# A change to a kernel

A Trainium2 kernel in raw Bass. Each change is traced through the code before it is run; then its result is given, and at the end why.

## The inputs

From the reference program:

~~~python
kernel_name = 'mk_xattn_seq_d4_seqx_r8_c7eb1f'
~~~

The reference program's inputs, by name, type and shape:

~~~text
x: float32 [4, 256, 256]
ctx_2048: float32 [4, 256, 256]
mask_BxS2_ik0: int32 [4, 256]
mask_1x1xSxS2_fc1: float32 [1, 1, 256, 256]
mask_Bx1xSxS2_ff1: float32 [4, 1, 256, 256]
mask_Bx1xSxS2_ff0: float32 [4, 1, 256, 256]
L0_xattn_q_w: float32 [256, 256]
L0_xattn_q_b: float32 [256]
L0_xattn_kv_w: float32 [256, 512]
L0_xattn_kv_b: float32 [512]
L0_xattn_out_w: float32 [256, 256]
L0_xattn_out_b: float32 [256]
L0_xattn_postnorm_w: float32 [256]
L0_xattn_mlp_w1: float32 [256, 1024]
L0_xattn_mlp_b1: float32 [1024]
L0_xattn_mlp_w2: float32 [1024, 256]
L0_xattn_mlp_b2: float32 [256]
L1_xattn_ln1_scale: float32 [256]
L1_xattn_ln1_offset: float32 [256]
L1_xattn_wq1: float32 [256, 2048]
L1_xattn_bq1: float32 [2048]
L1_xattn_wk1: float32 [256, 2048]
L1_xattn_bk1: float32 [2048]
L1_xattn_wv1: float32 [256, 2048]
L1_xattn_bv1: float32 [2048]
L1_xattn_wo1: float32 [2048, 256]
L1_xattn_bo1: float32 [256]
L1_xattn_bias_k1: float32 [1, 1, 16, 128]
L1_xattn_bias_v1: float32 [1, 1, 16, 128]
L1_xattn_ln2_scale: float32 [256]
L1_xattn_ln2_offset: float32 [256]
L1_xattn_wq2: float32 [256, 2048]
L1_xattn_bq2: float32 [2048]
L1_xattn_wk2: float32 [256, 2048]
L1_xattn_bk2: float32 [2048]
L1_xattn_wv2: float32 [256, 2048]
L1_xattn_bv2: float32 [2048]
L1_xattn_wo2: float32 [2048, 256]
L1_xattn_bo2: float32 [256]
L1_xattn_bias_k2: float32 [1, 1, 16, 128]
L1_xattn_bias_v2: float32 [1, 1, 16, 128]
L1_xattn_ln_mlp_scale: float32 [256]
L1_xattn_ln_mlp_offset: float32 [256]
L1_xattn_w_fc1: float32 [256, 1024]
L1_xattn_b_fc1: float32 [1024]
L1_xattn_w_fc2: float32 [1024, 256]
L1_xattn_b_fc2: float32 [256]
L2_xattn_ln1_s: float32 [256]
L2_xattn_ln1_b: float32 [256]
L2_xattn_w_qkv: float32 [256, 768]
L2_xattn_b_qkv: float32 [768]
L2_xattn_w_ao: float32 [256, 256]
L2_xattn_b_ao: float32 [256]
L2_xattn_ln2_s: float32 [256]
L2_xattn_ln2_b: float32 [256]
L2_xattn_w_q: float32 [256, 256]
L2_xattn_b_q: float32 [256]
L2_xattn_w_kv: float32 [256, 512]
L2_xattn_b_kv: float32 [512]
L2_xattn_w_co: float32 [256, 256]
L2_xattn_b_co: float32 [256]
L2_xattn_ln3_s: float32 [256]
L2_xattn_ln3_b: float32 [256]
L2_xattn_w1: float32 [256, 1024]
L2_xattn_b1: float32 [1024]
L2_xattn_w2: float32 [1024, 256]
L2_xattn_b2: float32 [256]
L3_xattn_Wq: float32 [256, 256]
L3_xattn_bq: float32 [256]
L3_xattn_Wk: float32 [256, 64]
L3_xattn_bk: float32 [64]
L3_xattn_Wv: float32 [256, 64]
L3_xattn_bv: float32 [64]
L3_xattn_Wo: float32 [256, 256]
L3_xattn_bo: float32 [256]
L3_xattn_gamma: float32 [256]
L3_xattn_beta: float32 [256]
~~~

## The kernel

This version passes the check below. Parts that the changes do not touch are left out, as marked.

~~~python
from contextlib import ExitStack
import concourse.bass as bass
from concourse import mybir
ALU = mybir.AluOpType
ACT = mybir.ActivationFunctionType
AX = mybir.AxisListType
F32 = mybir.dt.float32
I32 = mybir.dt.int32
P = 128
B = 4
T = 256
D = 256
KT = D // P
QT = T // P
F = 4 * D
FT = F // P
QUAD = 4
# ... lines 18 to 21 left out
KQ_BANK = [2, 2, 3, 2]
# ... lines 23 to 28 left out
WIDTHS = dict.fromkeys(COLS, KT) | dict.fromkeys(["b10", "b11", "b12"], FT) | {"k3": 1} | dict.fromkeys(
    ["bq1", "bk1", "key1", "bq2", "bk2", "key2"], G1 * H1)
ROWS = ["v0", "o0", "m0", "o1", "o2", "m1", "v2", "o2s", "v2c", "o2c", "m2", "v3", "o3", "gamma", "beta"]
COL_AT = {n: sum(WIDTHS[m] for m in COLS[:i]) for i, n in enumerate(COLS)}
NCOL = sum(WIDTHS.values())
class Tally:
    def __init__(self, base, per):
        self.base, self.per = {n: base.get(n, 1) for n in per}, per
    def at(self, name, turn, k=0):
        return turn * self.per[name] + (self.base[name] + k)
    def since(self, name, turn, k):
# ... lines 40 to 55 stand in the diff
    def unit(self, u):
        b, n = divmod(u, self.units)
# ... lines 58 to 96 stand in the diff
]
def build(nc, a):
    ctx = ExitStack()
    with ctx:
        def sb(name, shape, dt=F32):
            return ctx.enter_context(nc.sbuf_tensor(name, shape, dt))
        sems = {}
        def sem(name):
            if name not in sems:
                sems[name] = ctx.enter_context(nc.semaphore(name))
            return sems[name]
        bank = [ctx.enter_context(nc.psum_tensor(f"bank{i}", [P, 512], F32)) for i in range(8)]
        x_rows = sb("x_rows", [P, B * QT, D])
        y_rows = sb("y_rows", [P, B * QT, D])
        hT = sb("hT", [P, B, KT, T])
        ctxT = sb("ctxT", [P, B, KT, T])
# ... lines 113 to 115 left out
        rows = sb("rows", [P, len(ROWS), D])
        half = sb("half", [P, B * QT])
        w_qkv = [sb(f"w_qkv{i}", [P, 3, KT, D]) for i in range(2)]
        w_o = [sb(f"w_o{i}", [P, 2, D]) for i in range(2)]
        w_m1 = sb("w_m1", [P, KT, F])
        w_m2 = sb("w_m2", [P, FT, D])
        g_qkv = sb("g_qkv", [P, 3, KT, H1 * P])
        g_o = sb("g_o", [P, H1, D])
# ... lines 124 to 130 left out
        v_two = sb("v_two", [P, 2, 4, 2, D])
# ... lines 132 to 134 left out
        oT = sb("oT", [P, 2, 2, T])
# ... lines 136 to 150 left out
        key_out = sb("key_out", [G1 * H1, D])
# ... lines 152 to 162 left out
        def row2(name):
            return rows[:, ROWS.index(name):ROWS.index(name) + 1, :].to_broadcast([P, QT, D])
        base = {}
        def stage(turns, per):
            t = Tally(base, per)
            for n, v in per.items():
                base[n] = base.get(n, 1) + turns * v
            return t
        def small_stage(c):
# ... lines 172 to 178 stand in the diff
        def norm_stage(kind):
            n, turned, final = int(kind != "raw"), int(kind != "last"), int(kind == "last")
            st = stage(1, dict(l_bn=B * n, l_aggr=B * n, l_mv=B * n, l_ms=int(kind == "rms"), l_eps=n, l_rstd=n,
                               l_z=B * n, l_t=B * turned, l_h=B // 2 * turned, l_hv=B // 2 * turned,
                               l_out=B * final, l_store=16 * B * final))
# ... lines 184 to 215 left out
        def end(st, name, turns=B):
# ... lines 217 to 219 left out
        def _(sp):
            def load(dst, src, name):
                sp.dma_start(dst, src).then_inc(sem(name), 16)
# ... lines 223 to 225 left out
            load(hT[:, :, :, :], a["xT"].rearrange("b p k t -> p b k t"), "s_first")
# ... lines 227 to 229 left out
            load(ctxT[:, :, :, :], a["ctxT"].rearrange("b p k t -> p b k t"), "s_ctx")
            load(mask_i[:, :, :].rearrange("p b t -> p (b t)"), a["mask"].to_broadcast([P, B * T]), "s_mask")
            load(rows[:, 0:2, :].rearrange("p r d -> p (r d)"), a["rows"][:, 0:2 * D].to_broadcast([P, 2 * D]), "s_const")
            load(ident[:, :], a["ident"], "s_const")
            load(w_o[0][:, :, :], a["wo_0"], "s_const")
            load(x_rows[:, :, :], a["x"], "s_const")
            load(rows[:, 2:, :].rearrange("p r d -> p (r d)"), a["rows"][:, 2 * D:].to_broadcast([P, (len(ROWS) - 2) * D]), "s_rows")
# ... lines 237 to 239 left out
            def mask_loads(c, before):
                st = S["a" + c.name]
                for b in range(B):
                    if b < 2:
                        sp.wait_ge(sem("a_max"), end(before, "a_max", 1))
                    else:
                        sp.wait_ge(sem("a_max"), st.at("a_max", 0, (b - 1) * c.units))
# ... lines 247 to 279 left out
        def _(pe):
            mm = nc.tensor.matmul
            def norm(name, src=z):
                st = S[name]
                for b in range(B):
                    if src is z:
                        pe.wait_ge(sem("l_z"), st.at("l_z", 0, b + 1))
                    for q in range(QT):
                        for k in range(KT):
                            last = nc.tensor.transpose(bank[b][:, k * T + q * P:k * T + (q + 1) * P],
                                                       src[:, b * QT + q, k * P:(k + 1) * P], ident[:, :])
                    last.then_inc(sem("l_t"), 1)
                pe.wait_ge(sem("l_h"), end(name, "l_h", 1))
                pe.wait_ge(sem("l_hv"), end(name, "l_hv", 1))
            def attention(c):
                st = S["a" + c.name]
                w, wo = w_qkv[c.w], w_o[c.w]
# ... lines 297 to 335 stand in the diff
                            out = bank[u % QUAD][:, part * T:(part + 1) * T] if c.halves == 1 else bank[u % QUAD][:, :]
                            last = mm(out, q_res[at, b % 2, i * c.res + r, q * P:(q + 1) * P],
                                      kT[at, b % 2, i % c.ktiles, 0:c.kv * P], start=True, stop=True)
                            if part == QT // c.halves - 1:
                                last.then_inc(sem("a_scores"), 1)
                def transposes(u):
                    pe.wait_ge(sem("a_exp"), st.at("a_exp", 0, u + 1))
                    if u >= 2:
                        name, count = c.copied(u - 2)
                        pe.wait_ge(sem(name), st.at(name, 0, count))
                    out = bank[4 + u % 2]
                    for n in range(4):
                        t, q = (n, 0) if c.kv == 4 else (n // 2, n % 2)
                        last = nc.tensor.transpose(out[:, n * P:(n + 1) * P],
                                                   probs[:, u % PROBS, q * T + t * P:q * T + (t + 1) * P], ident[:, :])
                    last.then_inc(sem("a_t"), 1)
                def times_v(vq):
                    for u in range(QUAD * vq, QUAD * (vq + 1)):
                        name, count = c.copied(u)
# ... lines 355 to 360 stand in the diff
                        for u in range(QUAD * vq, QUAD * (vq + 1)):
                            b, i, half, r, j = c.unit(u)
                            if c.res == 2:
                                v = v_two[:, b % 2, t, r, i * P + SLOT * j:i * P + SLOT * (j + 1)]
                            else:
                                v = v_four[:, b % 2, t, r, SLOT * (j % 2):SLOT * (j % 2 + 1)]
                            n = 2 * T // c.kv
                            last = mm(bank[6][SLOT * j:SLOT * (j + 1), half * P:half * P + n], v,
                                      pT[:, u % TURNED, t * n:(t + 1) * n], start=(r == 0 and t == 0),
                                      stop=(r == c.res - 1 and t == c.kv - 1), skip_group_check=True)
                    last.then_inc(sem("a_pv"), 1)
                def reciprocals(tile):
                    pe.wait_ge(sem("a_recip"), st.at("a_recip", 0, tile + 1))
                    for q in range(QT):
# ... lines 375 to 412 stand in the diff
                for b in range(B):
                    for f in range(FT + 2):
                        if f < FT:
                            pe.wait_ge(sem("m_gelu"), st.since("m_gelu", b, f - 3))
                            for k in range(KT):
                                last = mm(bank[f % 4][:, 0:T], w_m1[:, k, f * P:(f + 1) * P],
                                          hT[:, b, k, :], start=(k == 0), stop=(k == KT - 1))
                            last.then_inc(sem("m_h"), 1)
                        if f >= 2:
# ... lines 422 to 424 left out
                            for q in range(QT):
                                last = mm(bank[6 + q][:, 0:D], h1T[:, f - 2, q * P:(q + 1) * P],
                                          w_m2[:, f - 2, :], start=(f == 2), stop=(f == FT + 1))
                    last.then_inc(sem("m_y"), 1)
            def wide(j):
                gs, st = S[f"g1{j}"], S[f"b1{j}"]
                for g in range(G1):
                    for b in range(B):
                        u = g * B + b
                        pe.wait_ge(sem("c_qkv"), gs.at("c_qkv", g, 16))
                        def kq(h):
# ... lines 436 to 444 left out
                            for k in range(KT):
                                mm(out[:, 0:T], g_qkv[:, 1, k, h * P:(h + 1) * P], ctxT[:, b, k, :],
                                   start=(k == 0), stop=(k == KT - 1))
                            for k in range(KT):
                                last = mm(out[:, T:2 * T], g_qkv[:, 0, k, h * P:(h + 1) * P], hT[:, b, k, :],
                                          start=(k == 0), stop=(k == KT - 1))
                            last.then_inc(sem("b_proj"), 1)
                        def values(t):
                            if t == 1:
                                pe.wait_ge(sem("b_tout"), st.at("b_tout", u))
                            for k in range(KT):
                                last = mm(bank[V_BANK[t]][:, :], ctxT[:, b, k, t * P:(t + 1) * P], g_qkv[:, 2, k, :],
                                          start=(k == 0), stop=(k == KT - 1))
                            last.then_inc(sem("b_proj"), 1)
                        def scores(h):
                            pe.wait_ge(sem("b_kq"), st.at("b_kq", u, h + 1))
                            for q in range(QT):
                                pe.wait_ge(sem("b_exp"), st.since("b_exp", u, 2 * (h - 1) + q + 1))
                                mm(bank[q][:, 0:K1], qT1[:, h % 2, q * P:(q + 1) * P], kT1[:, h % 2, :],
                                   start=True, stop=True).then_inc(sem("b_scores"), 1)
                        def transposes(h):
                            pe.wait_ge(sem("b_probs"), st.at("b_probs", u, h + 1))
                            pe.wait_ge(sem("b_tout"), st.at("b_tout", u, h))
                            if h == 0:
                                pe.wait_ge(sem("b_v"), st.at("b_v", u, 2))
                            for t in range(QT):
                                for q in range(QT):
                                    last = nc.tensor.transpose(bank[4][:, t * T + q * P:t * T + (q + 1) * P],
                                                               probs1[:, h % 2, q, t * P:(t + 1) * P], ident[:, :])
                            last.then_inc(sem("b_t"), 1)
                        def outputs(h):
                            if h == 0:
                                pe.wait_ge(sem("b_v"), st.at("b_v", u, 2))
                            pe.wait_ge(sem("b_tout"), st.at("b_tout", u, h + 1))
                            pe.wait_ge(sem("b_oout"), st.at("b_oout", u, h))
                            for t in range(QT):
                                last = mm(bank[6][:, 0:T], v1[:, t, h * P:(h + 1) * P], pT1[:, h % 2, t, :],
                                          start=(t == 0), stop=(t == QT - 1))
                            last.then_inc(sem("b_pv"), 1)
                        def project(h):
                            pe.wait_ge(sem("b_oout"), st.at("b_oout", u, h + 1))
                            if h == 0:
                                pe.wait_ge(sem("b_yout"), st.at("b_yout", u))
                                pe.wait_ge(sem("c_keyout"), gs.at("c_keyout", g))
                                pe.wait_ge(sem("c_o"), gs.at("c_o", g, 32))
                            for q in range(QT):
                                last = mm(bank[[5, 7][q]][:, 0:D], oT1[:, h, q * P:(q + 1) * P], g_o[:, h, :],
                                          start=(h == 0), stop=(h == H1 - 1))
                            if h == H1 - 1:
                                last.then_inc(sem("b_y"), 1)
# ... lines 495 to 511 left out
                        outputs(2)
                        transposes(3)
                        project(2)
                        outputs(3)
                        project(3)
                    pe.wait_ge(sem("b_yout"), st.at("b_yout", (g + 1) * B))
                    for h in range(H1):
                        last = mm(bank[7][0:G1 * H1, 0:D], g_key_v[:, h, :], g_o[:, h, :],
                                  start=(h == 0), stop=(h == H1 - 1))
                    last.then_inc(sem("c_key"), 1)
            def learned_key(j):
# ... lines 523 to 530 left out
                for b in range(B):
# ... lines 532 to 535 left out
                    for q in range(QT):
                        last = mm(bank[b][:, q * D:(q + 1) * D], p_keyT[:, (b * QT + q) * P:(b * QT + q + 1) * P],
# ... lines 538 to 562 left out
        def _(act):
            def norm(name, scale=None, offset=None):
                st = S[name]
                for b in range(0, B, 2):
                    act.wait_ge(sem("l_t"), st.at("l_t", 0, b + 1))
                    for k in range(KT):
                        last = nc.scalar.activation(hT[:, b, k, :], bank[b][:, k * T:(k + 1) * T], ACT.Identity,
                                                    bias=col(offset, k) if offset else 0.0,
                                                    scale=col(scale, k) if scale else 1.0)
                    last.then_inc(sem("l_h"), 1)
            def attention(c):
                st = S["a" + c.name]
                def keys(what, b):
                    m = c.use(what, b)
                    act.wait_ge(sem("a_proj"), st.at("a_proj", 0, m + 1))
                    if b >= 2:
                        act.wait_ge(sem("a_scores"), st.at("a_scores", 0, (b - 1) * c.units))
                    src = bank[c.bank_of(m)]
                    if c.kv == 4:
                        i = int(what[1])
                        last = nc.scalar.activation(kT[:, b % 2, i, :], src[:, :], ACT.Identity, bias=col(c.kcol, i))
                    else:
# ... lines 585 to 591 stand in the diff
                    act.wait_ge(sem("a_max"), st.at("a_max", 0, u + 1))
                    if tile >= 2 and u % (c.units // 2) == 0:
                        act.wait_ge(sem("a_recip"), st.at("a_recip", 0, tile - 1))
                    for q in ([half] if c.halves == 2 else range(QT)):
                        s = probs[:, u % PROBS, :] if c.halves == 2 else probs[:, u % PROBS, q * T:(q + 1) * T]
                        k = 0 if c.halves == 2 else q
                        last = nc.scalar.activation(s, s, ACT.Exp, bias=negmax[:, u % PROBS, k:k + 1], scale=-1.0,
                                                    accum_out=sums[:, tile % 2, q, j * c.res + r:j * c.res + r + 1])
                    last.then_inc(sem("a_exp"), 1)
                def turned(u):
                    act.wait_ge(sem("a_t"), st.at("a_t", 0, u + 1))
                    if u >= TURNED:
                        act.wait_ge(sem("a_pv"), st.at("a_pv", 0, (u - TURNED) // QUAD + 1))
                    nc.scalar.activation(pT[:, u % TURNED, :], bank[4 + u % 2][:, :], ACT.Copy).then_inc(sem("a_tout"), 1)
# ... lines 606 to 620 stand in the diff
                st = S[f"m{n}"]
                for b in range(B):
                    act.wait_ge(sem("m_y"), st.at("m_y", b))
                    for f in range(FT):
                        act.wait_ge(sem("m_h"), st.at("m_h", b, f + 1))
                        nc.scalar.activation(h1T[:, f, :], bank[f % 4][:, 0:T], gelu,
                                             bias=col(f"b1{n}", f)).then_inc(sem("m_gelu"), 1)
            def wide(j):
                st = S[f"b1{j}"]
                scale = P ** -0.5
                for g in range(G1):
                    for b in range(B):
                        u = g * B + b
                        def kq(h):
                            act.wait_ge(sem("b_proj"), st.at("b_proj", u, [1, 4, 5, 6][h]))
                            act.wait_ge(sem("b_scores"), st.since("b_scores", u, 2 * (h - 1)))
                            src = bank[KQ_BANK[h]]
                            nc.scalar.activation(kT1[:, h % 2, 0:T], src[:, 0:T], ACT.Identity,
# ... lines 639 to 641 left out
                            nc.scalar.activation(qT1[:, h % 2, :], src[:, T:2 * T], ACT.Identity,
                                                 bias=cols[:, bass.ds(g * H1 + (COL_AT[f"bq{j}"] + h), 1)])\
                                .then_inc(sem("b_kq"), 1)
                        def exps(h):
                            act.wait_ge(sem("b_t"), st.since("b_t", u, h - 1))
                            act.wait_ge(sem("b_negmax"), st.at("b_negmax", u, h + 1))
                            for q in range(QT):
                                nc.scalar.activation(probs1[:, h % 2, q, :], bank[q][:, 0:K1], ACT.Exp,
                                                     bias=stats1[:, h % 2, 1, q:q + 1], scale=scale,
                                                     accum_out=stats1[:, h % 2, 2, q:q + 1]).then_inc(sem("b_exp"), 1)
                        def turned(h):
                            act.wait_ge(sem("b_t"), st.at("b_t", u, h + 1))
                            act.wait_ge(sem("b_pv"), st.since("b_pv", u, h - 1))
                            nc.scalar.activation(pT1[:, h % 2, :, :].rearrange("p t q -> p (t q)"), bank[4][:, :],
                                                 ACT.Copy).then_inc(sem("b_tout"), 1)
                        kq(0)
                        exps(0)
                        kq(1)
                        kq(2)
                        turned(0)
                        exps(1)
                        kq(3)
                        turned(1)
                        exps(2)
                        turned(2)
                        exps(3)
                        turned(3)
# ... lines 669 to 693 left out
        def _(dve):
# ... lines 695 to 709 left out
            def rstd_of(name, kind, eps):
                st = S[name]
                dve.wait_ge(sem("l_mv"), st.at("l_mv", B))
                if kind == "rms":
                    v.tensor_tensor(ms[:, :], mv[:, :, 0], mv[:, :, 0], ALU.mult).then_inc(sem("l_ms"), 1)
# ... lines 715 to 717 left out
                else:
                    v.tensor_scalar(ms[:, :], mv[:, :, 1], eps, None, ALU.add).then_inc(sem("l_eps"), 1)
                dve.wait_ge(sem("l_rstd"), st.at("l_rstd", 0, 1))
            def norm(name, kind, src, eps=0.0, scale=None, offset=None):
# ... lines 722 to 732 left out
                for b in range(1, B, 2):
                    dve.wait_ge(sem("l_t"), st.at("l_t", 0, b + 1))
                    for k in range(KT):
                        turned = bank[b][:, k * T:(k + 1) * T]
# ... lines 737 to 757 left out
            def attention(c, dst, norm_name):
                st = S["a" + c.name]
                def queries(b):
                    m = c.use("q", b)
                    dve.wait_ge(sem("a_proj"), st.at("a_proj", 0, m + 1))
                    if b >= 2:
                        dve.wait_ge(sem("a_scores"), st.at("a_scores", 0, (b - 1) * c.units))
                    src = bank[c.bank_of(m)]
# ... lines 766 to 769 left out
                    last.then_inc(sem("a_pout"), 1)
                def values(what, b):
                    m = c.use(what, b)
                    dve.wait_ge(sem("a_proj"), st.at("a_proj", 0, m + 1))
                    if b >= 2:
                        dve.wait_ge(sem("a_pv"), st.at("a_pv", 0, (b - 1) * c.vqs))
                    t = 2 * int(what[1])
                    n, d = c.vw // SLOT, c.dh
                    to = v_two if c.res == 2 else v_four
                    src = bank[c.bank_of(m)][:, :].rearrange("p (t w) -> p t w", t=2)[:, :, 0:c.vw]
                    src = src.rearrange("p t (s r d) -> p t s r d", s=n, r=c.res)
                    add = row(c.vrow)[:, 0:c.vw].rearrange("p (s r d) -> p s r d", s=n, r=c.res)
                    for r in range(c.res):
                        for x in range(2):
                            out = to[:, b % 2, t + x, r, :].rearrange("p (s r d) -> p s r d", s=n, r=c.res)
                            last = v.tensor_tensor(out[:, :, r, :], src[:, x, :, r, :], add[:, :, r, :], ALU.add)
                    last.then_inc(sem("a_pout"), 1)
                def mask_for(b):
                    return mask_a[:, 0 if c.name == "2" else b % 2, :]
                def times_mask(u):
                    b = c.unit(u)[0]
                    dve.wait_ge(sem("a_scores"), st.at("a_scores", 0, u + 1))
                    if u >= PROBS:
                        dve.wait_ge(sem("a_t"), st.at("a_t", 0, u - PROBS + 1))
                    v.tensor_tensor(probs[:, u % PROBS, :], bank[u % QUAD][:, :],
                                    mask_m[:, 0 if c.name == "2" else b % 2, :], ALU.mult).then_inc(sem("a_masked"), 1)
                def maxima(u):
                    b = c.unit(u)[0]
                    if c.kinds == "mult":
                        dve.wait_ge(sem("a_masked"), st.at("a_masked", 0, u + 1))
                    else:
                        dve.wait_ge(sem("a_scores"), st.at("a_scores", 0, u + 1))
# ... lines 802 to 804 left out
                    src = out if c.kinds == "mult" else bank[u % QUAD][:, :]
                    n = 2 * T // (3 - c.halves)
                    for q in range(3 - c.halves):
                        at = slice(q * n, (q + 1) * n)
                        last = v.tensor_tensor_reduce(out[:, at], src[:, at], mask_for(b)[:, at], -c.scale, HIGHEST,
                                                      ALU.add, ALU.min, negmax[:, u % PROBS, q:q + 1])
                    last.then_inc(sem("a_max"), 1)
                def turned(u):
                    dve.wait_ge(sem("a_t"), st.at("a_t", 0, u + 1))
                    if u >= TURNED:
                        dve.wait_ge(sem("a_pv"), st.at("a_pv", 0, (u - TURNED) // QUAD + 1))
                    v.tensor_copy(pT[:, u % TURNED, :], bank[4 + u % 2][:, :]).then_inc(sem("a_toutv"), 1)
                def invert(tile):
                    n = 4 * c.res
                    dve.wait_ge(sem("a_exp"), st.at("a_exp", 0, (tile + 1) * c.units // 2))
# ... lines 820 to 828 left out
                def outputs(tile):
                    dve.wait_ge(sem("a_rt"), st.at("a_rt", 0, tile + 1))
                    v.tensor_copy(recipT[:, :], bank[6][:, T:2 * T]).then_inc(sem("a_rout"), 1)
                    if tile >= 4:
                        dve.wait_ge(sem("a_proj"), st.at("a_proj", 0, c.use("y", tile // 2 - 2) + 1))
                    dve.wait_ge(sem("a_rout"), st.at("a_rout", 0, tile + 1))
                    v.tensor_tensor(oT[:, tile // 2 % 2, tile % 2, :], bank[6][:, 0:T], recipT[:, :], ALU.mult)\
                        .then_inc(sem("a_oout"), 1)
                def add_outputs(b):
                    dve.wait_ge(sem("a_resid"), st.at("a_resid", 0, b + 1))
                    dve.wait_ge(sem("a_proj"), st.at("a_proj", 0, c.use("y", b) + 1))
                    yb = dst[:, b * QT:(b + 1) * QT, :]
                    v.tensor_tensor(yb, bank[7][:, :].rearrange("p (q d) -> p q d", q=QT), yb, ALU.add)\
                        .then_inc(sem("a_yout"), 1)
                    dve.wait_ge(sem("a_yout"), st.at("a_yout", 0, b + 1))
                    dve.sem_inc(sem("a_pout"), 1)
                    row_stats(norm_name, b, dst)
                queries(0)
                if c.name == "0":
                    dve.wait_ge(sem("s_const"), 64)
# ... lines 849 to 879 stand in the diff
                            values(what, b)
            def mlp(n, norm_name=None):
                st = S[f"m{n}"]
                for b in range(B):
                    xs = x_rows[:, bass.ds(b * QT, QT), :]
                    v.tensor_tensor(xs, xs, row2(f"m{n}"), ALU.add).then_inc(sem("m_resid"), 1)
                    dve.wait_ge(sem("m_resid"), st.at("m_resid", b, 1))
                    dve.wait_ge(sem("m_y"), st.at("m_y", b, 1))
                    for q in range(QT):
                        xq = x_rows[:, b * QT + q, :]
                        last = v.tensor_tensor(xq, bank[6 + q][:, 0:D], xq, ALU.add)
# ... lines 891 to 894 left out
            def wide(j):
                gs, st = S[f"g1{j}"], S[f"b1{j}"]
                v.memset(key_out[:, :], 0.0).then_inc(sem("e_bias"), 1)
                for q in range(B * QT):
                    last = v.tensor_tensor(x_rows[:, q, :], x_rows[:, q, :], row(f"o{j}"), ALU.add)
                last.then_inc(sem("e_bias"), 1)
                dve.wait_ge(sem("e_bias"), 2 * j)
                scale = P ** -0.5
                for g in range(G1):
                    for b in range(B):
                        u = g * B + b
                        def values(t):
# ... lines 907 to 909 left out
                            v.tensor_tensor(v1[:, t, :], bank[V_BANK[t]][:, :], g_bv[:, :], ALU.add).then_inc(sem("b_v"), 1)
                        def maxima(h):
                            for q in range(QT):
                                dve.wait_ge(sem("b_scores"), st.at("b_scores", u, 2 * h + q + 1))
                                v.tensor_reduce(stats1[:, h % 2, 0, q:q + 1], bank[q][:, 0:K1], AX.X,
                                                ALU.max).then_inc(sem("b_rmax"), 1)
                            dve.wait_ge(sem("b_rmax"), st.at("b_rmax", u, 2 * h + 2))
                            v.tensor_scalar(stats1[:, h % 2, 1, :], stats1[:, h % 2, 0, :], -scale, None,
                                            ALU.mult).then_inc(sem("b_negmax"), 1)
                        def normalise(h):
# ... lines 920 to 922 left out
                            for q in range(QT):
                                s = probs1[:, h % 2, q, :]
                                last = v.tensor_scalar(s, s, stats1[:, h % 2, 3, q:q + 1], None, ALU.mult)
# ... lines 926 to 930 left out
                        def outputs(h):
                            dve.wait_ge(sem("b_pv"), st.at("b_pv", u, h + 1))
                            if h == 0:
                                dve.wait_ge(sem("b_y"), st.at("b_y", u))
                            v.tensor_copy(oT1[:, h, :], bank[6][:, 0:T]).then_inc(sem("b_oout"), 1)
                        values(0)
                        values(1)
                        maxima(0)
                        normalise(0)
                        maxima(1)
                        normalise(1)
                        outputs(0)
                        maxima(2)
                        normalise(2)
                        outputs(1)
                        maxima(3)
                        normalise(3)
                        outputs(2)
                        outputs(3)
# ... lines 950 to 955 left out
                    v.tensor_tensor(key_out[:, :], bank[7][0:G1 * H1, 0:D], key_out[:, :],
                                    ALU.add).then_inc(sem("c_keyout"), 1)
            def learned_key(j, norm_name):
# ... lines 959 to 961 left out
                for b in range(B):
                    dve.wait_ge(sem("d_y"), st.at("d_y", 0, b + 1))
                    xs = x_rows[:, b * QT:(b + 1) * QT, :]
                    v.tensor_tensor(xs, bank[b][:, :].rearrange("p (q d) -> p q d", q=QT), xs,
                                    ALU.add).then_inc(sem("d_yout"), 1)
# ... lines 967 to 990 left out
        def _(pool):
# ... lines 992 to 995 left out
            def additive(c, b):
# ... lines 997 to 999 left out
                else:
                    pool.wait_ge(sem(f"a_maskin{b % 2}"), st.at(f"a_maskin{b % 2}", 0, 16 * (b // 2 + 1)))
                    if b >= 2:
                        pool.wait_ge(sem("a_max"), st.at("a_max", 0, (b - 1) * c.units))
# ... lines 1004 to 1008 left out
                ins.then_inc(sem("a_mask"), 1)
            def residual(c, b, dst, after, count):
                st = S["a" + c.name]
                if after:
                    pool.wait_ge(sem(after), count)
                nc.gpsimd.tensor_tensor(dst[:, b * QT:(b + 1) * QT, :], x_rows[:, b * QT:(b + 1) * QT, :], row2(c.orow),
                                        ALU.add).then_inc(sem("a_resid"), 1)
# ... lines 1016 to 1021 left out
            for b in range(B):
                if b >= 2:
                    pool.wait_ge(sem("a_max"), S["a0"].at("a_max", 0, (b - 1) * SMALL[0].units))
                nc.gpsimd.tensor_scalar(mask_a[:, b % 2, 0:T], mask_i[:, b, :], 0.0, BIG, ALU.is_equal, ALU.mult)\
                    .then_inc(sem("a_mask"), 1)
                if b == 0:
                    pool.wait_ge(sem("s_const"), 64)
# ... lines 1029 to 1043 left out
def _layouts(i):
# ... lines 1045 to 1047 left out
    def turned(x):
        return x.reshape(B, T, KT, P).transpose(0, 3, 2, 1)
# ... lines 1050 to 1086 left out
    for j in (1, 2):
# ... lines 1088 to 1091 left out
        kv = np.zeros((G1, P, H1, heads), np.float32)
# ... lines 1093 to 1123 left out
~~~

## The check

Each version is built for the chip and then run in the instruction-level simulator with its race detector on. The run must end, and the outputs must be finite and agree with the reference within bounds. A version can fail by a data race, a semaphore race, a deadlock, NaN or inf, wrong values, a read of memory that it has not written, or a refusal by the build. The simulator fills memory that was never written with NaN and refuses most reads of bytes that still belong to an earlier tile.

## Change 1, to the kernel above

~~~diff
--- before.py
+++ after.py
@@ -40,16 +40,15 @@
         return self.at(name, turn, max(k, 0))
 class Small:
     def __init__(self, name, kv=KT, res=2, kinds="mult", scale=1.0, vrow="", orow="", w=0, self_kv=False,
-                 at_once=2, lag=3, vector_copies=(), source="y"):
+                 vector_copies=()):
         self.name, self.kv, self.res, self.kinds, self.scale = name, kv, res, kinds, scale
         self.vrow, self.orow, self.w, self.self_kv = vrow, orow, w, self_kv
-        self.at_once, self.lag, self.vector_copies = at_once, lag, vector_copies
+        self.vector_copies = vector_copies
         self.qcol, self.kcol, self.dh = "q" + name, "k" + name, SLOT // res
         self.halves = 2 if kv == 4 else 1
         self.tile_vqs = res * self.halves
         self.vqs = 2 * self.tile_vqs
         self.units = QUAD * self.vqs
-        self.steps = self.units // at_once
         self.ktiles = 2 if res == 2 else 1
         self.vw = 256 if res == 2 else 64
         self.uses = self._bank_uses()
@@ -58,39 +57,45 @@
         i, n = divmod(n, QUAD * self.tile_vqs)
         half, n = divmod(n, QUAD * self.res)
         return b, i, half, n // QUAD, n % QUAD
-    def pv_step(self, vq):
-        return 2 * vq + 1 + self.lag + 2 if self.at_once == 2 else vq + self.lag + 1
-    def tile_step(self, tile):
-        return self.pv_step((tile + 1) * self.tile_vqs - 1)
-    def y_step(self, b):
-        return self.tile_step(2 * b + 1) + (2 if self.at_once == 2 else 1)
-    def last_step(self):
-        return self.y_step(B - 1) + 1
+    def pv_slot(self, vq):
+        return QUAD * vq + 3 + TURN_LAG + 2
+    def tile_slot(self, tile):
+        return self.pv_slot((tile + 1) * self.tile_vqs - 1)
+    def y_slot(self, b):
+        return self.tile_slot(2 * b + 1) + 3
+    def last_slot(self):
+        return self.y_slot(B - 1) + 2
     def loads(self):
         return ["q"] + [f"k{i}" for i in range(2 if self.kv == 4 else 1)] + [f"v{i}" for i in range(self.kv // 2)]
-    def projected(self, gs):
-        b, s = divmod(gs, self.steps)
-        at = [0, 1, 5] if self.at_once == 2 else range(len(self.loads()))
+    def projected(self, slot):
+        b, s = divmod(slot, self.units)
+        at = [0, 3, 12] if len(self.loads()) == 3 else [0, 4, 14, 18, 22]
         return [(n, b + 1) for n, x in zip(self.loads(), at) if x == s and b + 1 < B]
     def _bank_uses(self):
         out = [(n, 0) for n in self.loads()]
-        for gs in range(self.last_step() + 1):
-            out += [("y", b) for b in range(B) if self.y_step(b) == gs]
-            out += self.projected(gs)
+        for slot in range(self.last_slot() + 1):
+            out += [("y", b) for b in range(B) if self.y_slot(b) == slot]
+            out += self.projected(slot)
         return out
     def use(self, what, b):
         return self.uses.index((what, b))
     def bank_of(self, m):
         n = len(self.loads())
         return [7, 2, 3, 4, 5][m] if m < n else 7
+    def evacuated(self, what, b):
+        by_scalar = what[0] == "k"
+        mine = sum((w[0] == "k") == by_scalar for w, _ in self.uses[:self.use(what, b) + 1])
+        return ("a_kout" if by_scalar else "a_pout"), mine
     def by_vector(self, u):
         return u % QUAD in self.vector_copies
     def copied(self, u):
         mine = sum(self.by_vector(x) == self.by_vector(u) for x in range(u + 1))
         return ("a_toutv" if self.by_vector(u) else "a_tout"), mine
 SLOT = 32
+TURN_LAG = 5
+COPY_LAG = 3
 SMALL = [
-    Small("0", kv=4, kinds="add", scale=1.0 / 16, vrow="v0", orow="o0", w=0, at_once=4, lag=1, vector_copies=(3,)),
+    Small("0", kv=4, kinds="add", scale=1.0 / 16, vrow="v0", orow="o0", w=0, vector_copies=(3,)),
     Small("2", scale=0.25, vrow="v2", orow="o2s", w=1, self_kv=True),
     Small("2c", scale=0.25, vrow="v2c", orow="o2c", w=0),
     Small("3", res=4, kinds="add", scale=8.0 ** -0.5, vrow="v3", orow="o3", w=1, vector_copies=(3,)),
@@ -172,7 +177,7 @@
             units, tiles, copies = B * c.units, 2 * B, sum(c.by_vector(u) for u in range(B * c.units))
             return stage(1, dict(
                 a_maskin0=32 if c.name in ("2c", "3") else 0, a_maskin1=32 if c.name in ("2c", "3") else 0, a_mask=1 if c.name == "2" else B,
-                a_proj=len(c.uses), a_pout=len(c.uses), a_scores=units,
+                a_proj=len(c.uses), a_kout=sum(w[0] == "k" for w, _ in c.uses), a_pout=sum(w[0] != "k" for w, _ in c.uses), a_scores=units,
                 a_masked=units if c.kinds == "mult" else 0, a_max=units, a_exp=units, a_t=units,
                 a_tout=units - copies, a_toutv=copies, a_pv=B * c.vqs, a_inv=tiles, a_recip=tiles, a_rt=tiles,
                 a_rout=tiles, a_oout=tiles, a_resid=B, a_yout=B))
@@ -297,39 +302,39 @@
                 def keys(b, k, t):
                     src = hT if c.self_kv or t >= QT else ctxT
                     return src[:, b, k, t % QT * P:(t % QT + 1) * P]
-                def project(what, b):
+                def project(what, b, n):
                     m = c.use(what, b)
                     out = bank[c.bank_of(m)]
-                    if m >= len(c.loads()):
-                        pe.wait_ge(sem("a_pout"), st.at("a_pout", 0, m))
+                    if m >= len(c.loads()) and n == 0:
+                        name, count = c.evacuated(*c.uses[m - 1])
+                        pe.wait_ge(sem(name), st.at(name, 0, count))
                     if what == "q":
-                        for i in range(KT):
-                            for k in range(KT):
-                                last = mm(out[:, i * T:(i + 1) * T], w[:, 0, k, i * P:(i + 1) * P],
-                                          hT[:, b, k, :], start=(k == 0), stop=(k == KT - 1))
+                        for k in range(KT):
+                            last = mm(out[:, n * T:(n + 1) * T], w[:, 0, k, n * P:(n + 1) * P],
+                                      hT[:, b, k, :], start=(k == 0), stop=(k == KT - 1))
                     elif what[0] == "k":
-                        if c.name == "0":
+                        if c.name == "0" and b == 0:
                             pe.wait_ge(sem("s_ctx"), 16)
-                        i0 = int(what[1])
-                        for n in range(2 if c.kv == 4 else c.ktiles):
-                            src = [ctxT, hT][n] if c.kv == 4 else hT if c.self_kv else ctxT
-                            i = i0 if c.kv == 4 else n
+                        i = int(what[1]) if c.kv == 4 else n
+                        src = [ctxT, hT][n] if c.kv == 4 else hT if c.self_kv else ctxT
+                        if i < c.ktiles:
                             for k in range(KT):
                                 last = mm(out[:, n * T:(n + 1) * T], w[:, 1, k, i * P:(i + 1) * P],
                                           src[:, b, k, :], start=(k == 0), stop=(k == KT - 1))
+                            if i == c.ktiles - 1 and c.kv != 4:
+                                last.then_inc(sem("a_proj"), 1)
                     else:
-                        for n in range(2):
-                            for k in range(KT):
-                                last = mm(out[:, n * T:n * T + c.vw], keys(b, k, 2 * int(what[1]) + n),
-                                          w[:, 2, k, 0:c.vw], start=(k == 0), stop=(k == KT - 1))
-                    last.then_inc(sem("a_proj"), 1)
-                def scores(gs):
-                    units = range(gs * c.at_once, (gs + 1) * c.at_once)
+                        for k in range(KT):
+                            last = mm(out[:, n * T:n * T + c.vw], keys(b, k, 2 * int(what[1]) + n),
+                                      w[:, 2, k, 0:c.vw], start=(k == 0), stop=(k == KT - 1))
+                    if n == 1 and (what[0] != "k" or c.kv == 4):
+                        last.then_inc(sem("a_proj"), 1)
+                def scores(first):
                     free = "a_masked" if c.kinds == "mult" else "a_max"
-                    if units[-1] >= QUAD:
-                        pe.wait_ge(sem(free), st.at(free, 0, units[-1] - QUAD + 1))
+                    if first >= QUAD:
+                        pe.wait_ge(sem(free), st.at(free, 0, first + 2 - QUAD))
                     for part in range(QT // c.halves):
-                        for u in units:
+                        for u in (first, first + 1):
                             b, i, half, r, j = c.unit(u)
                             at = slice(SLOT * j, SLOT * (j + 1))
                             q = half if c.halves == 2 else part
@@ -355,6 +360,8 @@
                         if u == QUAD * vq + 3 or c.by_vector(u) != c.by_vector(u + 1):
                             pe.wait_ge(sem(name), st.at(name, 0, count))
                     tile, first = divmod(vq, c.tile_vqs)
+                    if vq % c.vqs == 0:
+                        pe.wait_ge(sem("a_pout"), st.at("a_pout", 0, c.evacuated(c.loads()[-1], vq // c.vqs)[1]))
                     if first == 0 and tile > 0:
                         pe.wait_ge(sem("a_oout"), st.at("a_oout", 0, tile))
                     for t in range(c.kv):
@@ -375,38 +382,45 @@
                         last = nc.tensor.transpose(bank[6][:, T + q * P:T + (q + 1) * P], recips[:, tile % 2, q, :],
                                                    ident[:, :])
                     last.then_inc(sem("a_rt"), 1)
-                def outputs(b):
-                    pe.wait_ge(sem("a_pout"), st.at("a_pout", 0, c.use("y", b)))
-                    pe.wait_ge(sem("a_oout"), st.at("a_oout", 0, 2 * b + 2))
-                    for q in range(QT):
-                        for i in range(KT):
-                            last = mm(bank[7][:, q * D:(q + 1) * D], oT[:, b % 2, i, q * P:(q + 1) * P], wo[:, i, :],
-                                      start=(i == 0), stop=(i == KT - 1))
-                    last.then_inc(sem("a_proj"), 1)
+                def outputs(b, q):
+                    if q == 0:
+                        name, count = c.evacuated(*c.uses[c.use("y", b) - 1])
+                        pe.wait_ge(sem(name), st.at(name, 0, count))
+                        pe.wait_ge(sem("a_oout"), st.at("a_oout", 0, 2 * b + 2))
+                    for i in range(KT):
+                        last = mm(bank[7][:, q * D:(q + 1) * D], oT[:, b % 2, i, q * P:(q + 1) * P], wo[:, i, :],
+                                  start=(i == 0), stop=(i == KT - 1))
+                    if q == 1:
+                        last.then_inc(sem("a_proj"), 1)
                 for what in c.loads():
-                    project(what, 0)
-                for gs in range(c.last_step() + 1):
-                    if gs < B * c.steps:
-                        if gs % c.steps == 0:
-                            n = c.use(c.loads()[-1], gs // c.steps) + 1
-                            pe.wait_ge(sem("a_pout"), st.at("a_pout", 0, n))
-                        scores(gs)
-                    if gs == 0 and c.name == "0":
-                        pe.wait_ge(sem("s_const"), 64)
-                    if 0 <= gs - c.lag < B * c.steps:
-                        for u in range((gs - c.lag) * c.at_once, (gs - c.lag + 1) * c.at_once):
-                            transposes(u)
+                    project(what, 0, 0)
+                    project(what, 0, 1)
+                for slot in range(c.last_slot() + 1):
+                    if slot < B * c.units and slot % 2 == 0:
+                        if slot % c.units == 0:
+                            n = [w for w in c.loads() if w[0] == "k"][-1]
+                            pe.wait_ge(sem("a_kout"), st.at("a_kout", 0, c.evacuated(n, slot // c.units)[1]))
+                            pe.wait_ge(sem("a_pout"), st.at("a_pout", 0, c.evacuated("q", slot // c.units)[1]))
+                        scores(slot)
+                    if slot == TURN_LAG:
+                        pe.wait_ge(sem("a_pout"), st.at("a_pout", 0, c.evacuated(c.loads()[-1], 0)[1]))
+                        if c.name == "0":
+                            pe.wait_ge(sem("s_const"), 64)
+                    if 0 <= slot - TURN_LAG < B * c.units:
+                        transposes(slot - TURN_LAG)
                     for vq in range(B * c.vqs):
-                        if c.pv_step(vq) == gs:
+                        if c.pv_slot(vq) == slot:
                             times_v(vq)
                     for tile in range(2 * B):
-                        if c.tile_step(tile) == gs:
+                        if c.tile_slot(tile) == slot:
                             reciprocals(tile)
                     for b in range(B):
-                        if c.y_step(b) == gs:
-                            outputs(b)
-                    for what, b in c.projected(gs):
-                        project(what, b)
+                        for q in range(QT):
+                            if c.y_slot(b) + q == slot:
+                                outputs(b, q)
+                    for n in range(2):
+                        for what, b in c.projected(slot - n) if slot >= n else []:
+                            project(what, b, n)
             def mlp(n):
                 st = S[f"m{n}"]
                 pe.wait_ge(sem("s_wm"), 32 * (n + 1))
@@ -585,7 +599,7 @@
                         for i in range(c.ktiles):
                             last = nc.scalar.activation(kT[:, b % 2, i, 0:T], src[:, i * T:(i + 1) * T], ACT.Identity,
                                                         bias=col(c.kcol, i))
-                    last.then_inc(sem("a_pout"), 1)
+                    last.then_inc(sem("a_kout"), 1)
                 def exps(u):
                     b, i, half, r, j = c.unit(u)
                     tile = 2 * b + i
@@ -606,15 +620,12 @@
                 for what in c.loads():
                     if what[0] == "k":
                         keys(what, 0)
-                for gs in range(B * c.steps + c.lag):
-                    if gs < B * c.steps:
-                        for u in range(gs * c.at_once, (gs + 1) * c.at_once):
-                            exps(u)
-                    if gs >= c.lag:
-                        for u in range((gs - c.lag) * c.at_once, (gs - c.lag + 1) * c.at_once):
-                            if not c.by_vector(u):
-                                turned(u)
-                    for what, b in c.projected(gs):
+                for slot in range(B * c.units + COPY_LAG):
+                    if slot < B * c.units:
+                        exps(slot)
+                    if slot >= COPY_LAG and not c.by_vector(slot - COPY_LAG):
+                        turned(slot - COPY_LAG)
+                    for what, b in c.projected(slot - 1) if slot >= 1 else []:
                         if what[0] == "k":
                             keys(what, b)
             def mlp(n, gelu):
@@ -849,31 +860,30 @@
                 for what in c.loads():
                     if what[0] == "v":
                         values(what, 0)
-                for gs in range(c.last_step() + 1):
+                if c.kinds == "mult":
+                    dve.wait_ge(sem("a_mask"), st.at("a_mask", 0, 1))
+                    times_mask(0)
+                for slot in range(c.last_slot() + 1):
+                    if slot < B * c.units:
+                        b, s = divmod(slot, c.units)
+                        if s == 0 and not (c.kinds == "mult" and b == 0) and c.name != "2":
+                            dve.wait_ge(sem("a_mask"), st.at("a_mask", 0, b + 1))
+                        if c.kinds == "mult" and slot + 1 < B * c.units:
+                            if s == c.units - 1 and c.name != "2":
+                                dve.wait_ge(sem("a_mask"), st.at("a_mask", 0, b + 2))
+                            times_mask(slot + 1)
+                        maxima(slot)
+                    if 0 <= slot - COPY_LAG < B * c.units and c.by_vector(slot - COPY_LAG):
+                        turned(slot - COPY_LAG)
                     for tile in range(2 * B):
-                        if c.tile_step(tile) + 1 == gs:
+                        if c.tile_slot(tile) - 1 == slot:
                             outputs(tile)
-                    if gs < B * c.steps:
-                        if gs % c.steps == 0:
-                            b = gs // c.steps
-                            dve.wait_ge(sem("a_mask"), st.at("a_mask", 0, 1 if c.name == "2" else b + 1))
-                        units = range(gs * c.at_once, (gs + 1) * c.at_once)
-                        if c.kinds == "mult":
-                            for u in units:
-                                times_mask(u)
-                        for u in units:
-                            maxima(u)
-                    if 0 <= gs - c.lag < B * c.steps:
-                        for u in range((gs - c.lag) * c.at_once, (gs - c.lag + 1) * c.at_once):
-                            if c.by_vector(u):
-                                turned(u)
-                    for tile in range(2 * B):
-                        if (tile + 1) * c.steps // 2 == gs:
+                        if (tile + 1) * c.units // 2 + 2 == slot:
                             invert(tile)
                     for b in range(B):
-                        if c.y_step(b) == gs:
+                        if c.y_slot(b) + 1 == slot:
                             add_outputs(b)
-                    for what, b in c.projected(gs):
+                    for what, b in c.projected(slot - 1) if slot >= 1 else []:
                         if what == "q":
                             queries(b)
                         elif what[0] == "v":
~~~

### Trace

1. Hunks, in order.
 - `Small.__init__`, slot functions: step counts become per-unit slots. `pv_slot`, `tile_slot`, `y_slot`, `last_slot`, `projected`, `_bank_uses`, `evacuated`, `TURN_LAG = 5`, `COPY_LAG = 3`.
 - `small_stage`: `a_kout` added; `a_pout` counts only non-k uses.
 - PE `project`/`scores`: projections split into halves `n`; scores two units at a time into banks 0 to 3.
 - `times_v`: new `a_pout` wait before reading V. `outputs(b, q)` split over two slots, bank 7. PE driver loop rewritten.
 - ScalarE: `keys` increments `a_kout`; loop per slot, copies three slots late.
 - VectorE: loop per slot, `times_mask` one unit ahead, `outputs`, `invert`, `add_outputs` moved.

2. Slot numbers. "0": kv 4, halves 2, tile_vqs 4, vqs 8, units 32. `pv_slot` = 4vq+10, `tile_slot` = 16t+22, `y_slot` = 32b+41, which is 9 within the next batch. "2" and "2c": units 16, tile_slot = 8t+14, y_slot = 16b+25, again 9. "3": units 32, same as "0". Projections start at 0, 4, 14, 18, 22 or 0, 3, 12, each finishing a slot later. Outputs take 9 and 10. Does a half-finished projection ever meet an output in bank 7? No: first halves and second halves miss 9 and 10 in both lists. The use order (y, then projected, per slot) equals PE order.

3. Counts of `a_proj`. q, v and kv-4 k increment at `n == 1`. For kv 2, `if i == c.ktiles - 1 and c.kv != 4` increments at n=1 when ktiles is 2 ("2", "2c") and at n=0 when it is 1 ("3"), where n=1 issues nothing and the bottom line skips k. One increment per use, so `m + 1` holds.

4. Evacuation counts. Within the attention stages, VectorE alone raises `a_pout`: `queries`, `values`, and `dve.sem_inc` after its own `a_yout` wait. Within them, ScalarE alone raises `a_kout`. For "0" the sequence is q, v0, v1 = 3 initially, then q1 at VectorE slot 1, v0 at 19, v1 at 23, q2 at 33, y0 at 42. The uses give the same order: q2 at 32, k0 at 36, y0 at 41, k1 at 46. Before y0, PE waits for k0 on `a_kout`; before k1, for y0 on `a_pout`. Every reuse of bank 7 waits on its latest reader.

5. Initial banks. In kv-2 stages v0 sits in bank 3, and PE now waits at slot 0 only for k0 and q. Scores of slot 2 write banks 2 and 3 with no `first >= QUAD` wait. Can they overwrite v0 unread? At slot 0, after scores into banks 0 and 1, `project("q", 1, 0)` has m = 3 and waits for `evacuated("v0", 0)`, a_pout = 2. PE issues in order, so bank 3 is free by slot 2. For "0", v0 and v1 in banks 4 and 5 are covered by the same wait with count 3, and again at `slot == TURN_LAG`.

6. Score banks. `st.at(free, 0, first + 2 - QUAD)`: for first = 4, two units freed, banks 0 and 1; for first = 30, 28 units, banks 2 and 3 last used by 26 and 27. Exact. Transposes wait for the copy of u-2 in the same bank.

7. Cross-engine cycle, VectorE copies. `turned(u)` is at VectorE slot u+3 but PE transposes u at slot u+5, so VectorE stalls ahead. For u = 7: PE slot 8 scores need 6 maxima, slot 10 need 8, slot 12 need 10; VectorE has finished maxima(10), giving 11. `times_v(0)` at slot 10 needs copies 0 to 3, done. No cycle. ScalarE `turned(s-3)` in slot s needs PE slot s+2, whose scores need s maxima; maxima do not depend on that copy.

8. Tightest place: VectorE slot 42 in "3". It runs maxima(42), `turned(39)`, then `add_outputs(0)`. PE slot 44 both transposes 39 and starts v0, which waits for y0 evacuated. Is that a cycle? In the PE loop `transposes(slot - TURN_LAG)` stands before `project`, and scores(44) need 42 maxima against 43. Transpose 39 waits for copy 37, made in ScalarE slot 40 from PE slot 42. VectorE then resumes, evacuates y0, and PE proceeds. Order inside the slot closes it.

9. Tile outputs. VectorE `outputs(t)` at 16t+21 waits for `a_rt` from PE 16t+22; scores there need 16t+20 maxima, available. `invert(t)` at 16t+18 precedes the reciprocals. Next tile's `times_v` at tile_slot+4 waits for `a_oout`. For units 16: invert 8t+10, outputs 8t+13, reciprocals 8t+14, next 8t+18. y at tile_slot+3 waits for `a_oout` 2b+2. Last: "2" ends at slot 75, y at 73 and 74, invert(7) at 66; all inside the loops.

10. Mask look-ahead. At VectorE slot 15 of "2c", `a_mask` must reach 2 before maxima(15). `additive` for b >= 2 waits for (b-1)*units maxima: at slot 31, mask 2 needs 16 and 31 exist. Stage "2" reads slot 0 of one mask and skips the waits. The mask DMA waits use the same thresholds. `times_mask(s+1)` needs scores of slot at most s+1, which need s-1 masked units, available.

11. Rings. V buffer: values(2) in "2" at VectorE slot 29 waits for 4 PVs, the last at PE slot 22; in "0", slot 51 against 38; in "3", 45 against 38. `queries(2)` waits for all scores of batch 0. The new `times_v` wait at vq % vqs == 0 covers V's first read: vq 4 of "2" at slot 26 against evacuation at 13. `probs` and `pT` keep explicit waits; PROBS and TURNED are left out, but with 4 or 8 the needed PE slots (u-PROBS+5, 4vq+10) are reachable.

12. PSUM groups. Each half completes its k loop at once, so `start` clearing the bank's written bits (the Trainium skill's PSUM page: a whole bank per quadrant) hits only finished halves, whose data stays. Bank 7 has no other writer between halves. Operands are unchanged and legal. `s_const` is awaited at slot 5, before `ident` is first used; `s_ctx` at the first k, before V reads `ctxT`.

13. Left out: the Pool order of residuals and the weight reload waits. The use-based indices stay consistent if they go through `c.use`. The riskiest new access is the bank 3 write at slot 2 in kv-2 stages, closed by the q projection's wait on v0; the riskiest new stall is slot 42/44 in "3", closed by transposes preceding project. No fault stands, so a pass is forecast.

Verdict before the run: it passes the check (chance of passing: 87 in 100).

### Result

The version passed the check. It also gave the right result on a Trainium2 chip.

## Why change 1 passed

A near version failed with a semaphore race:

~~~text
SemaphoreRace: DVE (I-13026) increments semaphore 108:a_pout from 4 to 5 and is not ordered after PE (I-252)'s wait for it >= 4, which can be met by Activation (I-9197) (incremented it to 3), Activation (I-9199) (incremented it to 4) and also by Activation (I-9197) (incremented it to 3) and this update: on hardware the wait may pass after either.
~~~

From that version to this one (the hunks that bear on the fault; 3 others are left out):

~~~diff
--- before.py
+++ after.py
@@ -83,4 +83,8 @@
         n = len(self.loads())
         return [7, 2, 3, 4, 5][m] if m < n else 7
+    def evacuated(self, what, b):
+        by_scalar = what[0] == "k"
+        mine = sum((w[0] == "k") == by_scalar for w, _ in self.uses[:self.use(what, b) + 1])
+        return ("a_kout" if by_scalar else "a_pout"), mine
     def by_vector(self, u):
         return u % QUAD in self.vector_copies
@@ -174,5 +178,5 @@
             return stage(1, dict(
                 a_maskin0=32 if c.name in ("2c", "3") else 0, a_maskin1=32 if c.name in ("2c", "3") else 0, a_mask=1 if c.name == "2" else B,
-                a_proj=len(c.uses), a_pout=len(c.uses), a_scores=units,
+                a_proj=len(c.uses), a_kout=sum(w[0] == "k" for w, _ in c.uses), a_pout=sum(w[0] != "k" for w, _ in c.uses), a_scores=units,
                 a_masked=units if c.kinds == "mult" else 0, a_max=units, a_exp=units, a_t=units,
                 a_tout=units - copies, a_toutv=copies, a_pv=B * c.vqs, a_inv=tiles, a_recip=tiles, a_rt=tiles,
@@ -394,8 +400,9 @@
                         if slot % c.units == 0:
                             n = [w for w in c.loads() if w[0] == "k"][-1]
-                            pe.wait_ge(sem("a_pout"), st.at("a_pout", 0, c.use(n, slot // c.units) + 1))
+                            pe.wait_ge(sem("a_kout"), st.at("a_kout", 0, c.evacuated(n, slot // c.units)[1]))
+                            pe.wait_ge(sem("a_pout"), st.at("a_pout", 0, c.evacuated("q", slot // c.units)[1]))
                         scores(slot)
                     if slot == TURN_LAG:
-                        pe.wait_ge(sem("a_pout"), st.at("a_pout", 0, len(c.loads())))
+                        pe.wait_ge(sem("a_pout"), st.at("a_pout", 0, c.evacuated(c.loads()[-1], 0)[1]))
                         if c.name == "0":
                             pe.wait_ge(sem("s_const"), 64)
@@ -593,5 +600,5 @@
                             last = nc.scalar.activation(kT[:, b % 2, i, 0:T], src[:, i * T:(i + 1) * T], ACT.Identity,
                                                         bias=col(c.kcol, i))
-                    last.then_inc(sem("a_pout"), 1)
+                    last.then_inc(sem("a_kout"), 1)
                 def exps(u):
                     b, i, half, r, j = c.unit(u)
~~~

The change moves the first score wait forward. Formerly PE waited before scores for the last load, so in the first batch for all five evacuations of "0", and who counted first did not matter. Now PE needs only q, k0 and k1, while v0 and v1 may still be in flight. All five loads have been projected, into banks 7, 2, 3, 4 and 5, and ScalarE drains the k banks while VectorE drains the rest.

The near version kept one `a_pout` and waited for `c.use(n, slot // c.units) + 1`, which is 3 for k1. `Tally` starts at 1, so that is the wait for 4 in the message. The two Activation increments, to 3 and 4, are likely k0 and k1; the DVE increment from 4 to 5 is likely v0. q, k0 and v0 also reach 4, so the scores could start without `kT` for k1.

`evacuated` gives each engine its own count: within the attention stages `a_kout` is raised in `keys` by ScalarE alone, and `a_pout` by VectorE alone. Each count then names one in-order prefix. The rule behind the message: an increment that could help to meet a wait in place of an awaited one must be ordered after that wait or after the increments that the wait counted. Later batches were held by the wait on the preceding use in `project` and `outputs`, which serialises bank 7.

The trace in hindsight. Step 4 decided it: "VectorE alone raises `a_pout`" and "ScalarE alone raises `a_kout`" are exactly what the near version lacked. The trace used this for bank 7 reuse and did not name the mixed-increment race; its last step ranked the bank 3 write as riskiest instead.

Recounted: 16t+22, 32b+41, 42 maxima at slot 44, and the slots of V evacuation.

Step 11 rested on a guess about PROBS and TURNED, and step 10 partly on left-out Pool and load lines; the pass in the simulator settles both doubts for its checks, and the chip run gave the right result.

To carry over. When a wait on a semaphore raised by two engines is lowered from the full count to a partial one, check whether another engine's increment can stand in for the awaited one; here a separate semaphore per engine made the count name the right copies.
